# A change to a kernel

A Trainium2 kernel in raw Bass. Each change is traced through the code before it is run; then its result is given, and at the end why.

## The inputs

From the reference program:

~~~python
kernel_name = 'mk_hybrid_d1_jaxref_r8_3eaab5'
~~~

The reference program's inputs, by name, type and shape:

~~~text
L0_attn_a_x: float32 [16, 256, 128]
L0_attn_a_w_qkv: float32 [384, 128]
L0_attn_a_w_out: float32 [128, 128]
L0_attn_b_ln_gamma: float32 [128]
L0_attn_b_ln_beta: float32 [128]
L0_attn_b_W_qkv: float32 [128, 384]
L0_attn_b_b_qkv: float32 [384]
L0_attn_b_W_proj: float32 [128, 128]
L0_attn_b_b_proj: float32 [128]
L0_ffn_cn_w1: float32 [128, 128]
L0_ffn_cn_b1: float32 [128]
L0_ffn_cn_w2: float32 [128, 64]
L0_ffn_cn_b2: float32 [64]
L0_ffn_cn_w3: float32 [64, 32]
L0_ffn_cn_b3: float32 [32]
L0_ffn_cn_w4: float32 [32, 1]
L0_ffn_cn_b4: float32 [1]
L0_ffn_gc_w1: float32 [128, 64]
L0_ffn_gc_b1: float32 [64]
L0_ffn_gc_w2: float32 [64, 32]
L0_ffn_gc_b2: float32 [32]
L0_ffn_gc_w3: float32 [32, 1]
L0_ffn_gc_b3: float32 [1]
L0_ffn_adaptive_range: float32 [1]
~~~

## The kernel

This version passes the check below. Parts that the changes do not touch are left out, as marked.

~~~python
from contextlib import ExitStack
import numpy as np
import concourse.bass as bass
from concourse import mybir
from concourse.alu_op_type import AluOpType as ALU
ACT = mybir.ActivationFunctionType
F32 = mybir.dt.float32
F32R = mybir.dt.float32r
BF16 = mybir.dt.bfloat16
AX = mybir.AxisListType.X
NB, T, D = 16, 256, 128
P = 128
NT = NB * T // P
H, DH = 16, 8
G, HG = 4, 4
GW = HG * DH
SL = 3 * GW
VB = 48
EPS = 1e-5
NEG = -1e30
# ... lines 21 to 26 stand in the diff
    eng.wait_ge(sem, value)
def over_batches(eng, body):
    for b in (0, 1):
        body(b, b % 2, b, 2)
    with eng.Fori(1, NB // 2 - 1) as it:
        body(2 * it, 0, 2, 2)
        body(2 * it + 1, 1, 2, 2)
    for b in (NB - 2, NB - 1):
        body(b, b % 2, 2, NB - 1 - b)
def build(nc, x, w_qkv, w_out, ln_gamma, ln_beta, W_qkv, b_qkv, W_proj, b_proj,
          cn_w1, cn_b1, cn_w2, cn_b2, cn_w3, cn_b3, cn_w4, cn_b4,
          gc_w1, gc_b1, gc_w2, gc_b2, gc_w3, gc_b3, adaptive_range, out):
    with ExitStack() as ctx:
        def sb(name, shape, dt=F32):
# ... lines 41 to 46 stand in the diff
        S["causal_qk"] = sb("causal_qk", [P, 2, P], BF16)
        S["causal_kq"] = sb("causal_kq", [P, 2, P], BF16)
        S["head_rows"] = sb("head_rows", [P, HG])
# ... lines 50 to 56 left out
        S["bproj"] = sb("bproj", [P, D])
        S["gamma"] = sb("gamma", [P, 1])
        S["beta"] = sb("beta", [P, 1])
# ... lines 60 to 66 stand in the diff
        S["cb3"] = sb("cb3", [P, 1])
        S["cb4"] = sb("cb4", [P, 1])
        S["g1"] = sb("g1", [P, D // 2])
        S["g2"] = sb("g2", [D // 2, D // 4])
        S["g3"] = sb("g3", [D // 4, P])
        S["g3c"] = sb("g3c", [D // 4, 1])
        S["gb1"] = sb("gb1", [D // 2, 1])
# ... lines 74 to 83 stand in the diff
        attention(nc, S, "a")
        feed_forward(nc, S, "f", None)
        attention(nc, S, "b")
        feed_forward(nc, S, "s", out)
def setup(nc, S, x, w_qkv, w_out, ln_gamma, ln_beta, W_qkv, b_qkv, W_proj, b_proj,
          cn_w1, cn_b1, cn_w2, cn_b2, cn_w3, cn_b3, cn_w4, cn_b4,
          gc_w1, gc_b1, gc_w2, gc_b2, gc_w3, gc_b3, adaptive_range):
    with ExitStack() as ctx:
        wa = ctx.enter_context(nc.sbuf_tensor("set_wa", [P, 3, D], F32))
        woa = ctx.enter_context(nc.sbuf_tensor("set_woa", [P, D], F32))
        woap = ctx.enter_context(nc.sbuf_tensor("woap", [P, D], F32))
# ... lines 95 to 102 stand in the diff
        x_in, w_in = sem("x_in"), sem("w_in")
        zeroed, shaped, made = sem("zeroed"), sem("shaped"), sem("made")
        permuted, turned = sem("permuted"), sem("turned")
        ctx.enter_context(nc.allow_non_contiguous_dma(reason="a few hundred bias values, once"))
        block = ctx.enter_context(nc.Block())
        X = S["X"]
        tiles = x.rearrange("b (t p) d -> p (b t) d", p=P)
        loads = [
            (wa[:], w_qkv.rearrange("(t p) c -> p t c", p=P)), (woa[:], w_out), (wb[:], W_qkv),
            (S["gamma"][:], ln_gamma.unsqueeze(1)), (S["beta"][:], ln_beta.unsqueeze(1)),
            (S["bproj"][:], b_proj.partition_broadcast(P)),
            (S["w1"][:], cn_w1), (S["w2"][:], cn_w2), (S["g1"][:], gc_w1), (S["g2"][:], gc_w2),
            (S["cb1"][:], cn_b1.unsqueeze(1)), (S["gb1"][:], gc_b1.unsqueeze(1)), (S["gb2"][:], gc_b2.unsqueeze(1)),
            (S["g3c"][:], gc_w3), (S["cb4"][:], cn_b4.partition_broadcast(P)),
            (S["gb3"][:], gc_b3.partition_broadcast(P)), (S["ar"][:], adaptive_range.partition_broadcast(P)),
# ... lines 118 to 136 left out
        def _(sp):
            for n in range(4):
                sp.dma_start(X[:, 8 * n:8 * n + 8, :], tiles[:, 8 * n:8 * n + 8, :]).then_inc(x_in, 16)
            for dst, src in loads[::2]:
                sp.dma_start(dst, src).then_inc(w_in, 16)
            sp.wait_ge(zeroed, 1)
            for dst, src in after_zero:
                sp.dma_start(dst, src).then_inc(w_in, 16)
            sp.wait_ge(x_in, 64)
        @block.scalar
        def _(act):
            for dst, src in loads[1::2]:
                act.dma_start(dst, src).then_inc(w_in, 16)
        @block.gpsimd
        def _(pool):
            g = nc.gpsimd
            g.memset(S["w3"][:], 0.0).then_inc(zeroed, 1)
            g.memset(S["ident"][:], 0.0)
# ... lines 155 to 164 stand in the diff
            g.affine_select(out=mask[:, 0, :], in_=mask[:, 0, :], compare_op=ALU.is_ge, fill=NEG,
                            base=0, pattern=[[-1, P]], channel_multiplier=1)
            g.affine_select(out=mask[:, 1, :], in_=mask[:, 1, :], compare_op=ALU.is_ge, fill=NEG,
# ... lines 168 to 188 stand in the diff
        def _(dve):
            v = nc.vector
            dve.wait_ge(w_in, 16 * NLOAD)
            dve.wait_ge(shaped, 2)
# ... lines 193 to 195 left out
            last.then_inc(permuted, 1)
            v.tensor_reduce(S["head_rows"][:], band[:], AX, ALU.add)
# ... lines 198 to 207 stand in the diff
            for n in range(2):
                v.tensor_copy(S["wqkb"][:, n, :, :].rearrange("p g (s r) -> p g s r", s=3), slots(wb[:, n * D:(n + 1) * D]))
            v.tensor_copy(S["wvb"][:].rearrange("p (w n r) -> p w n r", w=2, n=2),
                          wb[:, 2 * D:3 * D].rearrange("p (n w r) -> p w n r", n=2, w=2))
            dve.wait_ge(turned, 1)
            for n in range(2):
                v.tensor_copy(S["wqka"][:, n, :, :].rearrange("p g (s r) -> p g s r", s=3), slots(ps[:, 0, n * D:(n + 1) * D]))
            v.tensor_copy(S["wva"][:].rearrange("p (w n r) -> p w n r", w=2, n=2),
                          ps[:, 0, 2 * D:3 * D].rearrange("p (n w r) -> p w n r", n=2, w=2))
            v.tensor_copy(S["woa"][:], ps[:, 1, 0:D]).then_inc(made, 1)
            dve.wait_ge(made, 1)
        @block.tensor
        def _(pe):
            pe.wait_ge(w_in, 16 * NLOAD)
            pe.wait_ge(shaped, 2)
            for n in range(3):
                nc.tensor.transpose(ps[:, 0, n * D:(n + 1) * D], wa[:, n, :], S["ident"][:])
            pe.wait_ge(permuted, 1)
            nc.tensor.transpose(ps[:, 1, 0:D], woap[:], S["ident"][:]).then_inc(turned, 1)
def attention(nc, S, ph):
    causal = ph == "a"
    scale = float(np.float32(1) / np.sqrt(DH).astype(np.float32)) if causal else float(DH ** -0.5)
    PW = 384 if causal else 512
    X, ident = S["X"], S["ident"]
    wqk, wv, wo = S["wqk" + ph], S["wv" + ph], S["wo" + ph]
    with ExitStack() as ctx:
        def sb(name, shape, dt=F32):
            return ctx.enter_context(nc.sbuf_tensor(name + "_" + ph, shape, dt))
        def sem(name):
            return ctx.enter_context(nc.semaphore(name + "_" + ph))
        stats = sb("stats", [P, 2, 6])
        mv = sb("mv", [P, 2, 2])
        veps = sb("veps", [P, 2])
        rstd = sb("rstd", [P, 2])
        centred = sb("centred", [P, 2, D])
        xn0 = sb("xn0", [P, 2, D])
        xn = sb("xn", [P, 2, D])
# ... lines 245 to 251 left out
        os_ = sb("os", [P, 2 * T])
        rec = sb("rec", [P, 4 * 2 * HG])
        y = sb("y", [P, 2, D])
        yT = sb("yT", [P, T])
        ps = ctx.enter_context(nc.psum_tensor("ps_" + ph, [P, 8, 512], F32))
        ST = [ps[:, n, :] for n in range(2)]
        MX = [ps[:, 2 + n, :] for n in range(2)]
        O, GEN, TR, TAIL = (ps[:, n, :] for n in range(4, 8))
        xt, vg, gen, mt, mx, st, pv, ot, yt, pj = (sem(n) for n in (
            "xt_b", "vg_b", "gen_u", "mt_u", "mx_h", "st_h", "pv_u", "ot_b", "yt_b", "pj_b"))
        mrow, hi, kmr2, ex, osb, xnt, ytc = (sem(n) for n in ("mrow_u", "hi_u", "km2_u", "ex_h", "osb_b", "xnt_b", "ytc_b"))
        lo, red, mr, yn, res, vxr, lnr = (sem(n) for n in (
            "lo_u", "red_h", "mr_u", "yn_b", "res_b", "vx_b", "ln_b"))
# ... lines 265 to 270 stand in the diff
        @block.gpsimd
        def _(pool):
# ... lines 273 to 279 left out
            def norm(b, k):
                n, final = NORMS * b + k, k == NORMS - 1
                pool.wait_ge(vepsr, n + 1)
                nc.gpsimd.tensor_tensor(rstd[:], veps[:], S["minus_half"][:, 0:2], ALU.pow)
                src = xn0[:] if k else X[:, bass.ds(2 * b, 2), :]
                mean = mv[:, :, 0].unsqueeze(2).broadcast_to([P, 2, D])
                nc.gpsimd.tensor_tensor(centred[:], src, mean, ALU.subtract).then_inc(rsq, 1)
                pool.wait_ge(rsq, n + 1)
                if final:
                    wait(pool, xt, b)
                nc.gpsimd.tensor_tensor((xn if final else xn0)[:], centred[:], rstd[:].unsqueeze(2).broadcast_to([P, 2, D]),
                                        ALU.mult).then_inc(lnr if final else xn0r, 1)
            def mask_k(b, g):
                pool.wait_ge(lo, 4 * b + g + 1)
                nc.gpsimd.tensor_tensor(km[0:SL, g, 0:2, :], qk[0:SL, g, 1, :].bitcast(F32).unsqueeze(1).broadcast_to([SL, 2, T]),
# ... lines 295 to 322 stand in the diff
            def diagonal(bank):
                return bank.rearrange("p (n a k) -> p n a k", n=2, a=2)[:, :, 0, :]
            def turn_x(b):
                wait(pe, lnr, b + 1)
                wait(pe, res, b - 2)
                wait(pe, vxr, b)
                for t in range(2):
                    last = t_.transpose(TAIL[:, t * P:(t + 1) * P], xn[:, t, :], ident[:])
                last.then_inc(xt, 1)
            def make_v(b, par):
                wait(pe, xnt, b + 1)
                wait(pe, ytc, b - 1)
                for t in range(2):
                    last = t_.matmul(TAIL[:, t * P:(t + 1) * P], xnT[:, par, t * P:(t + 1) * P], wv[:], start=True, stop=True)
# ... lines 337 to 401 left out
            def turn_o(b, has_x):
                wait(pe, osb, b + 1)
                wait(pe, res, b)
# ... lines 405 to 470 left out
        def _(act):
            a = nc.scalar
            def copy_xT(b, par):
                act.wait_ge(xt, b + 1)
                if causal:
                    a.activation(xnT[:, par, :], TAIL[:, 0:T], ACT.Identity).then_inc(xnt, 1)
                else:
                    a.activation(xnT[:, par, :], TAIL[:, 0:T], ACT.Identity, bias=S["beta"][:],
                                 scale=S["gamma"][:]).then_inc(xnt, 1)
            def high_parts(b, g):
                act.wait_ge(gen, 4 * b + g + 1)
                if causal:
                    a.activation(qk[0:SL, g, :, :].rearrange("p n t -> p (n t)"), GEN[0:SL, :], ACT.Identity).then_inc(hi, 1)
                else:
                    for n in range(2):
                        last = a.activation(qk[0:SL, g, n, :], GEN[0:SL, n * T:(n + 1) * T], ACT.Identity,
                                            bias=S["bqk"][0:SL, n, g:g + 1])
                    last.then_inc(hi, 1)
            def mask_k(b, g):
                act.wait_ge(lo, 4 * b + g + 1)
                for i in (2, 3):
                    last = a.activation(km[0:SL, g, i, :], qk[0:SL, g, 1, :].bitcast(F32), ACT.Copy,
                                        scale=S["head_rows"][0:SL, i:i + 1])
                last.then_inc(kmr2, 1)
            def max_row(b, g):
                act.wait_ge(mt, 4 * b + g + 1)
                a.activation(qk[SL:P, g, 0, :], TR[SL:P, 0:T], ACT.Identity).then_inc(mrow, 1)
            def exponentials(b, g, i):
                act.wait_ge(st, 16 * b + 4 * g + i + 1)
                a.activation(probs[:, g % 2, i, 0:PW], ST[i % 2][:, 0:PW], ACT.Exp, scale=scale).then_inc(ex, 1)
            def copy_o(b):
                act.wait_ge(pv, 4 * b + 4)
                wait(act, ot, b)
                a.activation(os_[:], O, ACT.Identity).then_inc(osb, 1)
            def copy_yT(b):
                act.wait_ge(yt, b + 1)
                wait(act, pj, b)
                a.activation(yT[:], TAIL[:, 0:T], ACT.Identity).then_inc(ytc, 1)
# ... lines 509 to 540 left out
        def _(dve):
            v = nc.vector
            def source(b, k, t):
                return xn0[:, t, :] if k else X[:, bass.ds(2 * b + t, 1), :].rearrange("p a d -> p (a d)")
            def norm_sums(b, k):
                if k:
                    dve.wait_ge(xn0r, b + 1)
                else:
                    wait(dve, lnr, b)
                for t in range(2):
                    last = v.bn_stats(stats[:, t, :], source(b, k, t))
                last.then_inc(ln_step, 1)
            def norm_moments(b, k):
                for t in range(2):
                    last = v.bn_aggr(mv[:, t, :], stats[:, t, :])
                last.then_inc(ln_step, 1)
                dve.wait_ge(ln_step, 2 * (NORMS * b + k) + 2)
                v.tensor_scalar(veps[:], mv[:, :, 1], EPS, None, ALU.add).then_inc(vepsr, 1)
            def layernorm(b):
                for k in range(NORMS):
                    norm_sums(b, k)
                    dve.wait_ge(ln_step, 2 * (NORMS * b + k) + 1)
# ... lines 563 to 585 left out
            def maxima(b, g, heads):
                for i in heads:
# ... lines 588 to 591 left out
                    else:
                        v.reduce_max(rmax[:, g % 2, i, 0:2], MX[i % 2].rearrange("p (n k) -> p n k", k=T), AX).then_inc(red, 1)
            def spread_maxima(b, g):
# ... lines 595 to 601 left out
                v.tensor_scalar(o, r[:, :, 0:2].rearrange("p i t -> p t i"), -1.0, None, ALU.mult).then_inc(mr, 1)
            def normalise(b):
# ... lines 604 to 606 left out
                if causal:
# ... lines 608 to 614 left out
                wait(dve, yt, b)
                v.tensor_tensor(y[:].rearrange("p t (n d) -> p (t n) d", d=DH), o[:, :, 0:DH],
# ... lines 617 to 624 stand in the diff
                    (b2, g2), (b3, g3) = ((b + (g + n) // G, (g + n) % G) for n in (2, 3))
                    if behind == 2 and g == 0:
# ... lines 627 to 644 stand in the diff
                        spread_maxima(b2, g2)
            for g in range(G):
                v.tensor_copy(km[SL:P, g, :, :], S["max_row"][SL:P, :].unsqueeze(2).broadcast_to([P - SL, HG, T]))
# ... lines 648 to 655 left out
            maxima(0, 1, range(HG))
            spread_maxima(0, 1)
# ... lines 658 to 667 stand in the diff
    with ExitStack() as ctx:
        def sb(name, shape, dt=F32):
# ... lines 670 to 741 stand in the diff
                if j % 2 == 0:
                    wait(pe, g2a, n // 2 - 1)
                r = 64 * (j % 2)
                m_.matmul(H2[j // 2][r:r + 64, :], S["w2"][:], h1[:, j % 2, :], start=True, stop=True).then_inc(h2m, 1)
            def layer3(k, n):
                pe.wait_ge(g2a, 2 * k + n + 1)
                wait(pe, g3a, k)
                m_.matmul(H3[64 * n:64 * n + 64, :], S["w3"][:], h2[:, n, :], start=True, stop=True).then_inc(h3m, 1)
# ... lines 750 to 763 stand in the diff
                    layer3(k - 1, 1)
                layer1(k, 1)
# ... lines 766 to 819 stand in the diff
                wait(act, h2m, n - 1)
                a.activation(h1[:, j % 2, :], H1[j % 2], ACT.Gelu, bias=S["cb1"][:]).then_inc(g1a, 1)
            def gelu2(k, n):
                act.wait_ge(h2m, HB * k + 2 * n + 2)
                wait(act, h3m, 2 * k + n - 1)
                a.activation(h2[:, n, :], H2[n], ACT.Gelu, bias=S["cb2"][:]).then_inc(g2a, 1)
            def gelu3(k):
                act.wait_ge(h3m, 2 * k + 2)
                wait(act, h4m, k)
# ... lines 829 to 946 stand in the diff
          "L0_ffn_cn_w1", "L0_ffn_cn_b1", "L0_ffn_cn_w2", "L0_ffn_cn_b2", "L0_ffn_cn_w3", "L0_ffn_cn_b3",
          "L0_ffn_cn_w4", "L0_ffn_cn_b4", "L0_ffn_gc_w1", "L0_ffn_gc_b1", "L0_ffn_gc_w2", "L0_ffn_gc_b2",
# ... lines 949 to 964 left out
~~~

## The check

Each version is built for the chip and then run in the instruction-level simulator with its race detector on. The run must end, and the outputs must be finite and agree with the reference within bounds. A version can fail by a data race, a semaphore race, a deadlock, NaN or inf, wrong values, a read of memory that it has not written, or a refusal by the build. The simulator fills memory that was never written with NaN and refuses most reads of bytes that still belong to an earlier tile.

## Change 1, to the kernel above

~~~diff
--- before.py
+++ after.py
@@ -21,6 +21,7 @@
 CH = 512
 NCH = NB * T // CH
 CYCLES = 3
+SIGNS = (1.0, -1.0, 1.0)
 def wait(eng, sem, value):
     if isinstance(value, int) and value <= 0:
         return
@@ -41,6 +42,7 @@
             return ctx.enter_context(nc.sbuf_tensor(name, shape, dt))
         S = {}
         S["X"] = sb("X", [P, NT, D])
+        S["N"] = sb("N", [P, NT, D])
         S["ident"] = sb("ident", [P, P])
         S["minus_half"] = sb("minus_half", [P, 4])
         S["ident_h"] = sb("ident_h", [P, P], BF16)
@@ -60,7 +62,7 @@
         S["w1"] = sb("w1", [P, D])
         S["w2"] = sb("w2", [P, D // 2])
         S["w3"] = sb("w3", [P, D // 2])
-        S["w4"] = sb("w4", [P, P])
+        S["w4"] = sb("w4", [P, 4])
         S["w4c"] = sb("w4c", [P, 1])
         S["cb1"] = sb("cb1", [P, 1])
         S["cb2"] = sb("cb2", [P, 1])
@@ -74,10 +76,8 @@
         S["gb2"] = sb("gb2", [D // 4, 1])
         S["gb3"] = sb("gb3", [P, 1])
         S["ar"] = sb("ar", [P, 1])
-        S["ar3"] = sb("ar3", [P, 1])
+        S["ar3"] = sb("ar3", [P, 3])
         S["ar7"] = sb("ar7", [P, 1])
-        S["twist"] = sb("twist", [P, P])
-        S["pick"] = sb("pick", [P, 4, P], F32R)
         setup(nc, S, x, w_qkv, w_out, ln_gamma, ln_beta, W_qkv, b_qkv, W_proj, b_proj,
               cn_w1, cn_b1, cn_w2, cn_b2, cn_w3, cn_b3, cn_w4, cn_b4,
               gc_w1, gc_b1, gc_w2, gc_b2, gc_w3, gc_b3, adaptive_range)
@@ -95,8 +95,7 @@
         wb = ctx.enter_context(nc.sbuf_tensor("set_wb", [P, 3 * D], F32))
         band = ctx.enter_context(nc.sbuf_tensor("band", [P, HG, 4], F32))
         mask = ctx.enter_context(nc.sbuf_tensor("mask", [P, 2, P], F32))
-        pickf = ctx.enter_context(nc.sbuf_tensor("pickf", [P, 4, P], F32))
-        blocks = ctx.enter_context(nc.sbuf_tensor("blocks", [P, 4, GW], F32))
+        blocks = ctx.enter_context(nc.sbuf_tensor("blocks", [P, 4], F32))
         ps = ctx.enter_context(nc.psum_tensor("ps_setup", [P, 2, 512], F32))
         def sem(name):
             return ctx.enter_context(nc.semaphore("set_" + name))
@@ -155,10 +154,8 @@
             g.memset(mask[:], 0.0)
             g.memset(band[:], 1.0)
             g.memset(S["max_row"][:], 0.0)
-            g.memset(pickf[:], 0.0)
             g.memset(blocks[:], 1.0)
-            g.memset(S["minus_half"][:], -0.5)
-            g.memset(S["twist"][:], 0.0).then_inc(zeroed, 1)
+            g.memset(S["minus_half"][:], -0.5).then_inc(zeroed, 1)
             pool.wait_ge(zeroed, 2)
             g.affine_select(out=S["ident"][:], in_=S["ident"][:], compare_op=ALU.not_equal, fill=1.0,
                             base=0, pattern=[[-1, P]], channel_multiplier=1)
@@ -168,21 +165,15 @@
                             base=0, pattern=[[1, P]], channel_multiplier=-1)
             g.affine_select(out=S["max_row"][:], in_=S["max_row"][:], compare_op=ALU.not_equal, fill=1.0,
                             base=-SL, pattern=[[-DH, HG]], channel_multiplier=1)
-            g.affine_select(out=pickf[:], in_=pickf[:], compare_op=ALU.not_equal, fill=1.0,
-                            base=0, pattern=[[-32, 4], [0, P]], channel_multiplier=1)
-            for c0, shift, sign in ((0, 64, 1.0), (32, 64, -1.0), (64, -64, -1.0), (96, -64, 1.0)):
-                g.affine_select(out=S["twist"][:, c0:c0 + 32], in_=S["twist"][:, c0:c0 + 32],
-                                compare_op=ALU.not_equal, fill=sign, base=-(c0 + shift),
-                                pattern=[[-1, 32]], channel_multiplier=1)
             g.affine_select(out=band[:], in_=band[:], compare_op=ALU.is_ge, fill=0.0,
                             base=0, pattern=[[-DH, HG], [-GW, 4]], channel_multiplier=1)
             g.affine_select(out=blocks[:], in_=blocks[:], compare_op=ALU.is_ge, fill=0.0,
-                            base=0, pattern=[[-GW, 4], [0, GW]], channel_multiplier=1).then_inc(shaped, 1)
+                            base=0, pattern=[[-GW, 4]], channel_multiplier=1).then_inc(shaped, 1)
             pool.wait_ge(shaped, 1)
             g.affine_select(out=band[:], in_=band[:], compare_op=ALU.is_ge, fill=0.0,
                             base=DH - 1, pattern=[[DH, HG], [GW, 4]], channel_multiplier=-1)
             g.affine_select(out=blocks[:], in_=blocks[:], compare_op=ALU.is_ge, fill=0.0,
-                            base=GW - 1, pattern=[[GW, 4], [0, GW]], channel_multiplier=-1).then_inc(shaped, 1)
+                            base=GW - 1, pattern=[[GW, 4]], channel_multiplier=-1).then_inc(shaped, 1)
         def slots(v):
             return v.rearrange("p (g r) -> p g r", r=GW).unsqueeze(2).broadcast_to([v.shape[0], G, 3, GW])
         @block.vector
@@ -198,10 +189,10 @@
             v.tensor_copy(S["ident_h"][:], S["ident"][:])
             v.tensor_copy(S["causal_qk"][:], mask[:, 0, :].unsqueeze(1).broadcast_to([P, 2, P]))
             v.tensor_copy(S["causal_kq"][:], mask[:, 1, :].unsqueeze(1).broadcast_to([P, 2, P]))
-            v.tensor_copy(S["pick"][:], pickf[:])
-            v.tensor_scalar(S["w4"][:], blocks[:].rearrange("p j c -> p (j c)"), S["w4c"][:], None, ALU.mult)
+            v.tensor_scalar(S["w4"][:], blocks[:], S["w4c"][:], None, ALU.mult)
             v.tensor_copy(S["g3"][:], S["g3c"][:].broadcast_to([D // 4, P]))
-            v.tensor_scalar(S["ar3"][:], S["ar"][:], 0.3, None, ALU.mult)
+            for n, sign in enumerate(SIGNS):
+                v.tensor_scalar(S["ar3"][:, n:n + 1], S["ar"][:], 0.3 * sign, None, ALU.mult)
             v.tensor_scalar(S["ar7"][:], S["ar"][:], 0.7, None, ALU.mult)
             v.tensor_scalar(S["cb4"][:], S["cb4"][:], 0.5, None, ALU.mult)
             v.tensor_scalar(S["gb3"][:], S["gb3"][:], 0.5, None, ALU.mult)
@@ -265,6 +256,13 @@
         ln_step, max_step, rec_step = sem("ln_step"), sem("max_step"), sem("rec_step")
         vepsr, xn0r = sem("veps_n"), sem("xn0_b")
         filled, rsq, kmr = sem("filled"), sem("rsqrt_n"), sem("km_u")
+        ostats = sb("ostats", [P, 2, 6])
+        omv = sb("omv", [P, 2, 2, 2])
+        oveps = sb("oveps", [P, 2, 2])
+        orstd = sb("orstd", [P, 2, 2])
+        ocentred = sb("ocentred", [P, 2, 2, D])
+        out_step, ovepsr = sem("out_step"), sem("oveps_b")
+        orsq, onr, biased = sem("orsqrt_b"), sem("out_norm_b"), sem("biased_b")
         NORMS = 1 if causal else 2
         REC_STEPS = 1 if causal else 2
         block = ctx.enter_context(nc.Block())
@@ -295,28 +293,45 @@
                                         S["head_rows"][0:SL, 0:2].unsqueeze(2).broadcast_to([SL, 2, T]),
                                         ALU.mult).then_inc(kmr, 1)
             def add_bias(b):
-                pool.wait_ge(res, b + 1)
                 t = X[:, bass.ds(2 * b, 2), :]
-                nc.gpsimd.tensor_tensor(t, t, S["bproj"][:].unsqueeze(1).broadcast_to([P, 2, D]), ALU.add)
+                nc.gpsimd.tensor_tensor(t, t, S["bproj"][:].unsqueeze(1).broadcast_to([P, 2, D]), ALU.add).then_inc(biased, 1)
+            def out_centre(b, par):
+                pool.wait_ge(ovepsr, b + 1)
+                nc.gpsimd.tensor_tensor(orstd[:, par, :], oveps[:, par, :], S["minus_half"][:, 0:2], ALU.pow)
+                mean = omv[:, par, :, 0].unsqueeze(2).broadcast_to([P, 2, D])
+                nc.gpsimd.tensor_tensor(ocentred[:, par], X[:, bass.ds(2 * b, 2), :], mean, ALU.subtract).then_inc(orsq, 1)
+            def out_scale(b, par):
+                nc.gpsimd.tensor_tensor(S["N"][:, bass.ds(2 * b, 2), :], ocentred[:, par],
+                                        orstd[:, par, :].unsqueeze(2).broadcast_to([P, 2, D]), ALU.mult).then_inc(onr, 1)
             def batch(b, par, behind, ahead):
                 for g in range(G):
                     b3, g3 = b + (g + 3) // G, (g + 3) % G
+                    if behind == 2 and g == 2:
+                        pool.wait_ge(orsq, b - 1)
                     if ahead or g < 1:
                         mask_k(b3, g3)
+                    if behind == 2 and g == 1:
+                        out_centre(b - 2, par)
+                    if behind == 2 and g == 2:
+                        out_scale(b - 2, par)
                     if ahead == 2 and g >= G - 1 - NORMS and g < G - 1:
                         norm(b + 2, g - (G - 1 - NORMS))
-                    if behind == 2 and g == 0 and not causal:
-                        add_bias(b - 2)
+                    if ahead == 2 and g == 2 and not causal:
+                        add_bias(b + 2)
             for k in range(NORMS):
                 norm(0, k)
             for g in range(3):
                 mask_k(0, g)
             for k in range(NORMS):
                 norm(1, k)
+            if not causal:
+                add_bias(0)
+                add_bias(1)
             over_batches(pool, batch)
-            if not causal:
-                add_bias(NB - 2)
-                add_bias(NB - 1)
+            for b in (NB - 2, NB - 1):
+                out_centre(b, b % 2)
+                pool.wait_ge(orsq, b + 1)
+                out_scale(b, b % 2)
         @block.tensor
         def _(pe):
             t_ = nc.tensor
@@ -617,8 +632,20 @@
                                 rec[:].unsqueeze(2).broadcast_to([P, 4 * 2 * HG, DH]), ALU.mult).then_inc(yn, 1)
             def add_residual(b):
                 dve.wait_ge(pj, b + 1)
+                if not causal:
+                    dve.wait_ge(biased, b + 1)
                 t = X[:, bass.ds(2 * b, 2), :]
                 v.tensor_tensor(t, TAIL[:, 0:T].rearrange("p (t d) -> p t d", t=2), t, ALU.add).then_inc(res, 1)
+            def out_sums(b):
+                for t in range(2):
+                    last = v.bn_stats(ostats[:, t, :], X[:, bass.ds(2 * b + t, 1), :].rearrange("p a d -> p (a d)"))
+                last.then_inc(out_step, 1)
+            def out_moments(b, par):
+                for t in range(2):
+                    last = v.bn_aggr(omv[:, par, t, :], ostats[:, t, :])
+                last.then_inc(out_step, 1)
+                dve.wait_ge(out_step, 2 * b + 2)
+                v.tensor_scalar(oveps[:, par, :], omv[:, par, :, 1], EPS, None, ALU.add).then_inc(ovepsr, 1)
             def batch(b, par, behind, ahead):
                 more = ahead > 0
                 for g in range(G):
@@ -627,18 +654,26 @@
                         add_residual(b - 2)
                     if more or g < 2:
                         maxima(b2, g2, (0, 1))
+                    if behind == 2 and g == 0:
+                        dve.wait_ge(res, b - 1)
                     if more or g < 1:
                         low_parts(b3, g3)
                     if behind and g == 1:
                         normalise(b - 1)
                     if more and g == 3:
                         copy_v(b + 1, 1 - par)
+                    if behind == 2 and g == 0:
+                        out_sums(b - 2)
+                        dve.wait_ge(out_step, 2 * b - 3)
+                        wait(dve, onr, b - 2)
                     norm = {3 - NORMS: 0, 2: NORMS - 1}.get(g) if ahead == 2 else None
                     if norm is not None:
                         norm_sums(b + 2, norm)
                         dve.wait_ge(ln_step, 2 * (NORMS * (b + 2) + norm) + 1)
                     if more or g < 2:
                         maxima(b2, g2, (2, 3))
+                    if behind == 2 and g == 0:
+                        out_moments(b - 2, par)
                     if norm is not None:
                         norm_moments(b + 2, norm)
                     if more or g < 2:
@@ -658,10 +693,20 @@
             layernorm(1)
             over_batches(dve, batch)
             add_residual(NB - 2)
+            dve.wait_ge(res, NB - 1)
+            out_sums(NB - 2)
             normalise(NB - 1)
+            dve.wait_ge(out_step, 2 * NB - 3)
+            dve.wait_ge(onr, NB - 3)
+            out_moments(NB - 2, 0)
             add_residual(NB - 1)
+            dve.wait_ge(res, NB)
+            out_sums(NB - 1)
+            dve.wait_ge(out_step, 2 * NB - 1)
+            dve.wait_ge(onr, NB - 2)
+            out_moments(NB - 1, 1)
 def feed_forward(nc, S, ph, out):
-    X, ident = S["X"], S["ident"]
+    X, N, ident = S["X"], S["N"], S["ident"]
     TT = CH // P
     HB = NCH // 2
     STEPS = 2 * CYCLES
@@ -670,72 +715,63 @@
             return ctx.enter_context(nc.sbuf_tensor(name + "_" + ph, shape, dt))
         def sem(name):
             return ctx.enter_context(nc.semaphore(name + "_" + ph))
-        o = sb("o", [P, NCH, CH])
-        t = sb("t", [P, NCH, CH])
-        xn = sb("xn", [P, 2, TT, D])
-        stats = sb("stats", [P, TT, 6])
-        mv = sb("mv", [P, 2, TT, 2])
-        veps = sb("veps", [P, 2, TT])
-        rstd = sb("rstd", [P, 2, TT])
+        O1 = sb("O1", [P, NT, D])
+        before, after = (N, O1, N), (O1, N, X)
+        oT = sb("oT", [P, 2, HB, CH])
+        prod = sb("prod", [P, 2, TT, D])
         sums = sb("sums", [P, NB])
-        gh1 = sb("gh1", [D // 2, NB])
-        gh2 = sb("gh2", [D // 4, NB])
-        gate = sb("gate", [P, NB])
-        offs = sb("offs", [P, NB])
-        off = sb("off", [P, 2, 2])
+        gh1 = sb("gh1", [D // 2, NB // 2])
+        gh2 = sb("gh2", [D // 4, NB // 2])
+        gate = sb("gate", [P, 2, NB // 2])
+        offs = sb("offs", [P, 2, NB // 2])
+        off = sb("off", [P, 2, TT * HB, 3])
         h1 = sb("h1", [P, 2, CH])
         h2 = sb("h2", [P, 2, CH])
         h3 = sb("h3", [P, CH])
-        th = sb("th", [P, CH])
-        c = sb("c", [P, CH])
-        chigh = sb("chigh", [P, CH], F32R)
-        clow = sb("clow", [P, CH], F32R)
-        z_o = sb("z_o", [P, 2, CH])
-        z_t = sb("z_t", [P, 2, CH])
+        th = sb("th", [P, TT * HB])
+        cm = sb("cm", [P, TT * HB, 3])
+        c = sb("c", [P, 2, TT * HB, 3])
         ps = ctx.enter_context(nc.psum_tensor("ps_" + ph, [P, 8, CH], F32))
-        H1, H2, BC = [ps[:, n, :] for n in (0, 1)], [ps[:, n, :] for n in (2, 3)], [ps[:, n, :] for n in (4, 5)]
+        H1, H2, TU = [ps[:, n, :] for n in (0, 1)], [ps[:, n, :] for n in (2, 3)], [ps[:, n, :] for n in (4, 5)]
         H3, H4 = ps[:, 6, :], ps[:, 7, :]
-        lnr, ln_step, xt, ocp, tw, tcp = (sem(n) for n in ("ln_c", "ln_step", "xt_c", "o_c", "tw_c", "t_c"))
-        gmm, gact, goff, off_step = (sem(n) for n in ("gate_mm", "gate_act", "offsets", "off_step"))
-        h1m, h2m, h3m, h4m, bcm = (sem(n) for n in ("h1m", "h2m", "h3m", "h4m", "bcm"))
-        g1a, g2a, g3a, tha = (sem(n) for n in ("g1a", "g2a", "g3a", "tha"))
-        c_step, cr, zr, odone = (sem(n) for n in ("c_step", "c_ready", "z_ready", "o_done"))
-        tdone, fin, xdone = sem("t_done"), sem("fin"), sem("x_done")
-        vepsr, rsq = sem("veps_c"), sem("rsqrt_c")
-        stored = sem("stored")
+        turned, gmm, h1m, h2m, h3m, h4m = (sem(n) for n in ("turned", "gate_mm", "h1m", "h2m", "h3m", "h4m"))
+        copied, gact, g1a, g2a, g3a, tha = (sem(n) for n in ("copied", "gate_act", "g1a", "g2a", "g3a", "tha"))
+        goff, off_step, c_step, cr = (sem(n) for n in ("offsets", "off_step", "c_step", "c_ready"))
+        prod_step, updated = sem("prod_step"), sem("updated")
+        based, stored = sem("based"), sem("stored")
         block = ctx.enter_context(nc.Block())
-        def over_chunks(eng, body):
-            for i in range(2):
-                body(i, i % 2)
-            with eng.Fori(1, NCH // 2) as it:
-                body(2 * it, 0)
-                body(2 * it + 1, 1)
+        def tiles_of(buffer, k, j):
+            n = TT * (HB * (k % 2) + j)
+            return buffer[:, n:n + TT, :]
         @block.tensor
         def _(pe):
             m_ = nc.tensor
-            def turn(i, par):
-                wait(pe, lnr, i + 1)
-                wait(pe, ocp, i - 1)
-                for n in range(TT):
-                    last = m_.transpose(H1[par][:, n * P:(n + 1) * P], xn[:, par, n, :], ident[:])
-                last.then_inc(xt, 1)
-                wait(pe, ocp, i + 1)
-                wait(pe, tcp, i - 1)
-                m_.matmul(H2[par], S["twist"][:], o[:, bass.ds(i, 1), :].rearrange("p a n -> p (a n)"),
-                          start=True, stop=True).then_inc(tw, 1)
-            over_chunks(pe, turn)
-            m_.matmul(H3[0:D // 2, 0:NB], S["g1"][:], sums[:], start=True, stop=True).then_inc(gmm, 1)
-            pe.wait_ge(gact, 1)
-            m_.matmul(H3[0:D // 4, 0:NB], S["g2"][:], gh1[:], start=True, stop=True).then_inc(gmm, 1)
-            pe.wait_ge(gact, 2)
-            m_.matmul(H3[:, 0:NB], S["g3"][:], gh2[:], start=True, stop=True).then_inc(gmm, 1)
-            pe.wait_ge(gact, 3)
-            pe.wait_ge(tcp, NCH)
+            def turn(k, j):
+                n = HB * k + j
+                wait(pe, updated, HB * (k - 2) + j + 1 if k >= 2 else 0)
+                wait(pe, copied, n - 1)
+                src = tiles_of(before[k // 2], k, j)
+                for q in range(TT):
+                    last = m_.transpose(TU[n % 2][:, q * P:(q + 1) * P], src[:, q, :], ident[:])
+                last.then_inc(turned, 1)
+            def gate_layer(blk, layer):
+                cols = NB // 2
+                if layer == 0:
+                    pe.wait_ge(copied, HB * (blk + 1))
+                    wait(pe, tha, blk)
+                    m_.matmul(H4[0:D // 2, 0:cols], S["g1"][:], sums[:, cols * blk:cols * (blk + 1)], start=True,
+                              stop=True).then_inc(gmm, 1)
+                elif layer == 1:
+                    pe.wait_ge(gact, 3 * blk + 1)
+                    m_.matmul(H4[0:D // 4, 0:cols], S["g2"][:], gh1[:], start=True, stop=True).then_inc(gmm, 1)
+                else:
+                    pe.wait_ge(gact, 3 * blk + 2)
+                    m_.matmul(H4[:, 0:cols], S["g3"][:], gh2[:], start=True, stop=True).then_inc(gmm, 1)
             def layer1(k, j):
                 n = HB * k + j
-                wait(pe, odone, HB * (k - 2) + j + 1 if k >= 2 else 0)
+                pe.wait_ge(copied, n + 1)
                 wait(pe, g1a, n - 1)
-                m_.matmul(H1[j % 2], S["w1"][:], o[:, HB * (k % 2) + j, :], start=True, stop=True).then_inc(h1m, 1)
+                m_.matmul(H1[j % 2], S["w1"][:], oT[:, k % 2, j, :], start=True, stop=True).then_inc(h1m, 1)
             def layer2(k, j):
                 n = HB * k + j
                 pe.wait_ge(g1a, n + 1)
@@ -750,14 +786,13 @@
             def layer4(k):
                 pe.wait_ge(g3a, k + 1)
                 wait(pe, tha, k)
-                m_.matmul(H4, S["w4"][:], h3[:], start=True, stop=True).then_inc(h4m, 1)
-            def spread(k, j):
-                n = HB * k + j
-                if j == 0:
-                    pe.wait_ge(cr, k + 1)
-                wait(pe, zr, n - 1)
-                m_.matmul(BC[j % 2], S["pick"][:, j, :], chigh[:], start=True, stop=False)
-                m_.matmul(BC[j % 2], S["pick"][:, j, :], clow[:], start=False, stop=True).then_inc(bcm, 1)
+                if k < 2:
+                    pe.wait_ge(gact, 3 * (k + 1))
+                for q in range(TT):
+                    last = m_.matmul(H4[:, HB * q:HB * (q + 1)], h3[:, q * P:(q + 1) * P], S["w4"][:], start=True, stop=True)
+                last.then_inc(h4m, 1)
+            for j in range(HB):
+                turn(0, j)
             for k in range(STEPS):
                 layer1(k, 0)
                 if k:
@@ -766,54 +801,50 @@
                 if k:
                     layer4(k - 1)
                 layer2(k, 0)
+                if k < 2:
+                    gate_layer(k, 0)
                 layer1(k, 2)
-                if k:
-                    spread(k - 1, 0)
                 layer2(k, 1)
+                if k < 2:
+                    gate_layer(k, 1)
                 layer1(k, 3)
-                if k:
-                    spread(k - 1, 1)
+                if k < STEPS - 1:
+                    turn(k + 1, 0)
                 layer2(k, 2)
-                if k:
-                    spread(k - 1, 2)
+                if k < 2:
+                    gate_layer(k, 2)
+                if k < STEPS - 1:
+                    turn(k + 1, 1)
                 layer3(k, 0)
                 layer2(k, 3)
-                if k:
-                    spread(k - 1, 3)
-            k = STEPS - 1
-            layer3(k, 1)
-            layer4(k)
-            pe.wait_ge(g1a, HB * STEPS)
-            def turn_back(n):
-                pe.wait_ge(odone, HB * (STEPS - 2) + n + 1)
-                wait(pe, xdone, n - 1)
-                for q in range(TT):
-                    last = m_.transpose(H1[n % 2][:, q * P:(q + 1) * P], o[:, n, q * P:(q + 1) * P], ident[:])
-                last.then_inc(fin, 1)
-            for j in range(HB):
-                turn_back(j)
-                spread(k, j)
-            for j in range(HB):
-                turn_back(HB + j)
+                if k < STEPS - 1:
+                    turn(k + 1, 2)
+                    turn(k + 1, 3)
+            layer3(STEPS - 1, 1)
+            layer4(STEPS - 1)
         @block.scalar
         def _(act):
             a = nc.scalar
-            def copies(i, par):
-                act.wait_ge(xt, i + 1)
-                for n in range(2):
-                    last = a.activation(o[:, bass.ds(i, 1), n * T:(n + 1) * T].rearrange("p a n -> p (a n)"),
-                                        H1[par][:, n * T:(n + 1) * T], ACT.Identity,
-                                        accum_out=sums[:, bass.ds(2 * i + n, 1)])
-                last.then_inc(ocp, 1)
-                act.wait_ge(tw, i + 1)
-                a.activation(t[:, bass.ds(i, 1), :].rearrange("p a n -> p (a n)"), H2[par], ACT.Identity).then_inc(tcp, 1)
-            over_chunks(act, copies)
-            act.wait_ge(gmm, 1)
-            a.activation(gh1[:], H3[0:D // 2, 0:NB], ACT.Gelu, bias=S["gb1"][:], scale=1.0 / T).then_inc(gact, 1)
-            act.wait_ge(gmm, 2)
-            a.activation(gh2[:], H3[0:D // 4, 0:NB], ACT.Gelu, bias=S["gb2"][:]).then_inc(gact, 1)
-            act.wait_ge(gmm, 3)
-            a.activation(gate[:], H3[:, 0:NB], ACT.Tanh, bias=S["gb3"][:], scale=0.5).then_inc(gact, 1)
+            def copy(k, j):
+                n = HB * k + j
+                act.wait_ge(turned, n + 1)
+                wait(act, h1m, HB * (k - 2) + j + 1 if k >= 2 else 0)
+                if k < 2:
+                    for m in range(2):
+                        last = a.activation(oT[:, k % 2, j, m * T:(m + 1) * T], TU[n % 2][:, m * T:(m + 1) * T],
+                                            ACT.Identity, accum_out=sums[:, 2 * n + m:2 * n + m + 1])
+                else:
+                    last = a.activation(oT[:, k % 2, j, :], TU[n % 2], ACT.Identity)
+                last.then_inc(copied, 1)
+            def gate_activation(blk, layer):
+                cols = NB // 2
+                act.wait_ge(gmm, 3 * blk + layer + 1)
+                if layer == 0:
+                    a.activation(gh1[:], H4[0:D // 2, 0:cols], ACT.Gelu, bias=S["gb1"][:], scale=1.0 / T).then_inc(gact, 1)
+                elif layer == 1:
+                    a.activation(gh2[:], H4[0:D // 4, 0:cols], ACT.Gelu, bias=S["gb2"][:]).then_inc(gact, 1)
+                else:
+                    a.activation(gate[:, blk, :], H4[:, 0:cols], ACT.Tanh, bias=S["gb3"][:], scale=0.5).then_inc(gact, 1)
             def gelu1(k, j):
                 n = HB * k + j
                 act.wait_ge(h1m, n + 1)
@@ -829,118 +860,104 @@
                 a.activation(h3[:], H3, ACT.Gelu, bias=S["cb3"][:]).then_inc(g3a, 1)
             def tanh(k):
                 act.wait_ge(h4m, k + 1)
-                wait(act, cr, k)
-                a.activation(th[:], H4, ACT.Tanh, bias=S["cb4"][:], scale=0.5).then_inc(tha, 1)
+                wait(act, c_step, k)
+                a.activation(th[:], H4[:, 0:TT * HB], ACT.Tanh, bias=S["cb4"][:], scale=0.5).then_inc(tha, 1)
+            for j in range(HB):
+                copy(0, j)
             for k in range(STEPS):
                 gelu1(k, 0)
                 if k:
-                    gelu2(k - 1, 1)
                     gelu3(k - 1)
                 gelu1(k, 1)
                 if k:
                     tanh(k - 1)
+                if k < 2:
+                    gate_activation(k, 0)
                 gelu1(k, 2)
+                if k < 2:
+                    gate_activation(k, 1)
                 gelu1(k, 3)
+                if k < 2:
+                    gate_activation(k, 2)
+                if k < STEPS - 1:
+                    copy(k + 1, 0)
                 gelu2(k, 0)
-            k = STEPS - 1
-            gelu2(k, 1)
-            gelu3(k)
-            tanh(k)
+                if k < STEPS - 1:
+                    copy(k + 1, 1)
+                    copy(k + 1, 2)
+                gelu2(k, 1)
+                if k < STEPS - 1:
+                    copy(k + 1, 3)
+            gelu3(STEPS - 1)
+            tanh(STEPS - 1)
         @block.vector
         def _(dve):
             v = nc.vector
-            def source(i, n):
-                return X[:, bass.ds(TT * i + n, 1), :].rearrange("p a d -> p (a d)")
-            def norm_sums(i):
-                for n in range(TT):
-                    last = v.bn_stats(stats[:, n, :], source(i, n))
-                last.then_inc(ln_step, 1)
-            def norm_moments(i, par):
-                for n in range(TT):
-                    last = v.bn_aggr(mv[:, par, n, :], stats[:, n, :])
-                last.then_inc(ln_step, 1)
-                dve.wait_ge(ln_step, 2 * i + 2)
-                v.tensor_scalar(veps[:, par, :], mv[:, par, :, 1], EPS, None, ALU.add).then_inc(vepsr, 1)
-            def norm_apply(i, par):
-                dve.wait_ge(rsq, i + 1)
-                wait(dve, xt, i - 1)
-                for n in range(TT):
-                    last = v.tensor_scalar(xn[:, par, n, :], source(i, n), mv[:, par, n, 0:1], rstd[:, par, n:n + 1],
-                                           ALU.subtract, ALU.mult)
-                last.then_inc(lnr, 1)
-            def norm(i, par):
-                norm_sums(i)
-                dve.wait_ge(ln_step, 2 * i + 1)
-                if not (isinstance(i, int) and i == 0):
-                    norm_apply(i - 1, 1 - par)
-                norm_moments(i, par)
-            over_chunks(dve, norm)
-            norm_apply(NCH - 1, 1)
-            dve.wait_ge(gact, 3)
-            v.tensor_scalar(offs[:], gate[:], S["ar7"][:], 0.1, ALU.mult, ALU.add).then_inc(off_step, 1)
-            dve.wait_ge(off_step, 1)
-            for j in range(HB):
-                r = slice(32 * j, 32 * j + 32)
-                last = v.tensor_copy(off[r, :, :], offs[r, :].rearrange("p (a j h) -> p a j h", a=2, j=HB)[:, :, j, :])
-            last.then_inc(goff, 1)
-            dve.wait_ge(goff, 1)
+            def offsets(blk):
+                dve.wait_ge(gact, 3 * (blk + 1))
+                v.tensor_scalar(offs[:, blk, :], gate[:, blk, :], S["ar7"][:], 0.1, ALU.mult, ALU.add).then_inc(off_step, 1)
+                dve.wait_ge(off_step, blk + 1)
+                batch_of = offs[:, blk, :].rearrange("p (j h) -> p h j", h=2).unsqueeze(2).broadcast_to([P, 2, TT // 2, HB])
+                for n, sign in enumerate(SIGNS):
+                    last = v.tensor_scalar(off[:, blk, :, n].rearrange("p (h l j) -> p h l j", h=2, j=HB), batch_of,
+                                           sign, None, ALU.mult)
+                last.then_inc(goff, 1)
             def coupling(k):
                 dve.wait_ge(tha, k + 1)
-                for n in range(2):
-                    last = v.tensor_scalar(c[:, n * T:(n + 1) * T], th[:, n * T:(n + 1) * T], S["ar3"][:],
-                                           off[:, k % 2, n:n + 1], ALU.mult, ALU.add)
-                last.then_inc(c_step, 1)
-                dve.wait_ge(c_step, 2 * k + 1)
-                wait(dve, bcm, HB * k)
-                v.tensor_copy(chigh[:], c[:]).then_inc(c_step, 1)
-                dve.wait_ge(c_step, 2 * k + 2)
-                v.tensor_tensor(clow[:], c[:], chigh[:].bitcast(F32), ALU.subtract).then_inc(cr, 1)
+                v.tensor_tensor(cm[:], th[:].unsqueeze(2).broadcast_to([P, TT * HB, 3]),
+                                S["ar3"][:].unsqueeze(1).broadcast_to([P, TT * HB, 3]), ALU.mult).then_inc(c_step, 1)
+                dve.wait_ge(c_step, k + 1)
+                if k < 2:
+                    dve.wait_ge(goff, k + 1)
+                v.tensor_tensor(c[:, k % 2], cm[:], off[:, k % 2], ALU.add).then_inc(cr, 1)
             def update(k, j):
-                n, q = HB * k + j, HB * (k % 2) + j
-                again = k < STEPS - 2
-                dve.wait_ge(bcm, n + 1)
-                wait(dve, tdone, HB * (k - 2) + j + 1 if k >= 2 else 0)
-                z = v.tensor_tensor(z_t[:, j % 2, :], BC[j % 2], t[:, q, :], ALU.mult)
-                if again:
-                    wait(dve, tdone, n - 1)
-                    z = v.tensor_tensor(z_o[:, j % 2, :], BC[j % 2], o[:, q, :], ALU.mult)
-                z.then_inc(zr, 1)
-                dve.wait_ge(zr, n + 1)
-                v.tensor_tensor(o[:, q, :], o[:, q, :], z_t[:, j % 2, :], ALU.add).then_inc(odone, 1)
-            dve.wait_ge(tcp, NCH)
-            for k in range(1, STEPS):
-                coupling(k - 1)
-                for j in range(HB):
-                    update(k - 1, j)
-            def add(n):
-                dve.wait_ge(fin, n + 1)
-                x = X[:, TT * n:TT * (n + 1), :].rearrange("p a d -> p (a d)")
-                v.tensor_tensor(x, H1[n % 2], x, ALU.add).then_inc(xdone, 1)
-            k = STEPS - 1
-            coupling(k)
-            for j in range(HB):
-                add(j)
-                update(k, j)
-            for j in range(HB):
-                add(HB + j)
+                n = HB * k + j
+                src = tiles_of(before[k // 2], k, j)
+                cj = c[:, k % 2].rearrange("p (q j) s -> p q j s", j=HB)[:, :, j, :]
+                if j == 0:
+                    dve.wait_ge(cr, k + 1)
+                for half in range(2):
+                    this, other = slice(64 * half, 64 * half + 64), slice(64 - 64 * half, 128 - 64 * half)
+                    last = v.tensor_tensor(prod[:, j % 2, :, this].rearrange("p q (s r) -> p q s r", s=2),
+                                           src[:, :, other].rearrange("p q (s r) -> p q s r", s=2),
+                                           cj[:, :, half:half + 2].unsqueeze(3).broadcast_to([P, TT, 2, D // 4]), ALU.mult)
+                last.then_inc(prod_step, 1)
+            def finish(k, j):
+                n = HB * k + j
+                dst = tiles_of(after[k // 2], k, j)
+                dve.wait_ge(prod_step, n + 1)
+                if k // 2 == CYCLES - 1:
+                    dve.wait_ge(based, n - HB * (STEPS - 2) + 1)
+                    base = dst
+                else:
+                    base = tiles_of(before[k // 2], k, j)
+                v.tensor_tensor(dst, base, prod[:, j % 2], ALU.add).then_inc(updated, 1)
+            for k in range(STEPS):
+                if k < 2:
+                    offsets(k)
+                coupling(k)
+                update(k, 0)
+                for j in range(1, HB):
+                    if k * HB + j >= 2:
+                        dve.wait_ge(updated, HB * k + j - 1)
+                    update(k, j)
+                    finish(k, j - 1)
+                finish(k, HB - 1)
         @block.gpsimd
         def _(pool):
-            def inverse_root(i, par):
-                pool.wait_ge(vepsr, i + 1)
-                nc.gpsimd.tensor_tensor(rstd[:, par, :], veps[:, par, :], S["minus_half"][:, 0:TT], ALU.pow).then_inc(rsq, 1)
-            over_chunks(pool, inverse_root)
-            for k in range(STEPS - 2):
+            for k in (STEPS - 2, STEPS - 1):
                 for j in range(HB):
-                    q = HB * (k % 2) + j
-                    pool.wait_ge(zr, HB * k + j + 1)
-                    nc.gpsimd.tensor_tensor(t[:, q, :], t[:, q, :], z_o[:, j % 2, :], ALU.subtract).then_inc(tdone, 1)
+                    pool.wait_ge(updated, HB * (k - 2) + j + 1)
+                    x = tiles_of(X, k, j)
+                    nc.gpsimd.tensor_tensor(x, x, tiles_of(before[CYCLES - 1], k, j), ALU.add).then_inc(based, 1)
         if out is not None:
             tiles = out.rearrange("b (t p) d -> p (b t) d", p=P)
             @block.sync
             def _(sp):
-                for n in range(NCH):
-                    sp.wait_ge(xdone, n + 1)
-                    sp.dma_start(tiles[:, TT * n:TT * (n + 1), :], X[:, TT * n:TT * (n + 1), :]).then_inc(stored, 16)
+                for k in (STEPS - 2, STEPS - 1):
+                    for j in range(HB):
+                        sp.wait_ge(updated, HB * k + j + 1)
+                        sp.dma_start(tiles_of(tiles, k, j), tiles_of(X, k, j)).then_inc(stored, 16)
                 sp.wait_ge(stored, 16 * NCH)
 INPUTS = ["L0_attn_a_x", "L0_attn_a_w_qkv", "L0_attn_a_w_out", "L0_attn_b_ln_gamma", "L0_attn_b_ln_beta",
           "L0_attn_b_W_qkv", "L0_attn_b_b_qkv", "L0_attn_b_W_proj", "L0_attn_b_b_proj",
~~~

### Trace

1. Diff, in order.
 - Constants: `SIGNS` added.
 - Buffers: `S["N"]` [P,32,128] added, `w4` becomes [P,4], `ar3` [P,3], `twist`/`pick` removed.
 - Setup: `blocks` becomes [P,4], `pickf` is removed, and the second `zeroed` increment moves to the `minus_half` memset.
 - Attention Pool: `add_bias` runs before the residual and raises `biased`; `out_centre`/`out_scale` write N.
 - Attention Vector: `out_sums`/`out_moments` added with `out_step`, `ovepsr`, and waits on `onr`.
 - Feed-forward: `oT`, `prod`, `O1`, `cm`, `c`; banks TU 4-5, and H4 shared by gate and layer 4; PE, ACT, DVE, Pool and SP orders rewritten.

2. Setup. `zeroed` still reaches 2: w3, then `minus_half`. The two selects on `blocks` keep p-32j>=0 and 31-p+32j>=0, so column j is 1 on partitions 32j..32j+31. `w4` is that mask times `w4c`. The second `shaped` increment precedes the Vector read. `ar3` columns are 0.3·ar·(1,-1,1). Nothing printed still reads `pick` or `twist`.

3. Bias moved early: can Pool overwrite X before its layernorm has read it? Phase b has NORMS=2. Pool runs `norm(b+2,0)` at g=1, which reads X after `vepsr` (so after Vector's bn_stats), and waits on `rsq`. At g=2 `norm(b+2,1)` reads only `xn0`; then `add_bias(b+2)` writes. Batches 0 and 1 are biased before the loop, and b+2 reaches 15 at b=13. The residual waits `biased >= b+1`; one Pool increment per batch makes this exact. The write is ordered on both sides.

4. Output norm counts. Batch b handles c=b-2. `wait_ge(res, b-1)` is c+1, after the residual. `out_step` 2b-3 is 2c+1, and inside the moments 2c+2. c=0 gives 1 and 2; c=5 gives 11 and 12; c=15 gives 31 and 32. `ostats` is rewritten only after the previous bn_aggr was awaited. In the loop Vector waits `onr >= c`; at the tail 13 for c=14 and 14 for c=15, which is c-1. Is the weaker tail unsafe? `omv`, `oveps`, `orstd` and `ocentred` have two slots, and slot c%2 was last used by c-2, whose scale gives onr=c-1. The weaker value is sufficient.

5. Cycle between Pool and Vector? Vector at batch b g=0 needs `out_scale(b-3)`, issued by Pool in batch b-1 g=2, behind `mask_k(b,1)`, which needs `low_parts(b,1)` from Vector batch b-1 g=2. All earlier. Pool's `out_centre(b-2)` at g=1 needs `ovepsr` b-1, raised by Vector at g=0. Pool waits `orsq >= b-1` before scaling, so the pow result and the centred data have landed. The tail follows the same order. No cycle appears.

6. Feed-forward PE/ACT order, k=0. Turns 0..3 alternate with copies (`copied >= n-1`). L1(0,0), L1(0,1), L2(0,0), gate0 (`copied>=4`), L1(0,2), L2(0,1), gate1 (`gact>=1`), L1(0,3), T(1,0), L2(0,2), gate2, T(1,1), L3(0,0), L2(0,3), T(1,2), T(1,3). ACT: g1(0,0), g1(0,1), ga0, g1(0,2), ga1, g1(0,3), ga2, copy(1,0), g2(0,0), copy(1,1), copy(1,2). L3(0,0) needs `g2a>=1`, issued before copy(1,1); copy(1,2) needs turned 7, from T(1,2) after L3(0,0). T(1,3) needs copied 6. Every wait is met.

7. k=1. L4(0) needs g3a 1 and gact 3, both earlier. Gate0(1) needs tha 1: ACT does g1(1,1) (h1m 6, h2m 4) then tanh(0) (h4m 1). T(2,0) needs updated 1, from Vector step 0, which needs gact 3 and tha 1 only. Vector's `offsets(1)` needs gact 6, from gate2(1) behind T(2,0); updated 1 came earlier. Iteration 5 issues no turns, and the tail is L3(5,1), L4(5), against gelu3, tanh. No deadlock.

8. PSUM banks. The Trainium skill's page "PSUM — Partial Sum Buffer" says two engines on one bank and quadrant at once collide. H4: gate layers wait on `gact` for the previous read, gate0(1) waits `tha>=1`, L4(1) waits `gact>=6`, later L4(k) wait `tha>=k`. TU[n%2] waits copy n-2. H3 waits g3a. The four layer-4 matmuls with start=True clear one another's bits, but each is a complete product in disjoint columns, so nothing is lost.

9. Layer-4 layout. `lhsT=h3[:, qP:(q+1)P]` and rhs `w4` [128,4] give tokens on partitions and columns 4q+j. `off` is laid out (h l j) with q=2h+l, and `offs` column 2j+h is the batch of chunk j. They agree; `cj` picks (q, j) the same way.

10. Rotation algebra. The old twist gave rows 0-31 +o[64..95], 32-63 -o[96..127], 64-95 -o[0..31], 96-127 +o[32..63]. New half 0 uses signs c[0:2]=(+,-) on features 64..127; half 1 uses c[1:3]=(-,+) on 0..63. Identical. `c` is sign·(0.3·ar·th+offs), also identical.

11. Could `update(k,0)` overwrite `prod[0]` while `finish(k-1,2)` reads it? No direct `updated` wait stands there. Yet `coupling(k)` is issued later on Vector, and its multiply's `c_step` and then `cr` completions are awaited first. The PSUM page calls Vector's queue strict FIFO, so those later completions cover it. For j=1 the wait is 4k, for j=3 it is 4k+2; each covers finish n-2. `finish` waits `prod_step >= n+1`.

12. N and O1 swap. k=2 reads O1, written at k=0; T(2,j) waits updated j+1, and tanh(2) follows all four turns, ordering Vector's own reads. finish(2,j) overwrites N after T(0,j) was copied. For k=4,5 Pool waits updated 9..16, adds N to X, and raises `based` 1..8; `finish` waits n-15, also 1..8. `th` waits `c_step>=k`, and `cm` is protected by `cr`. SP waits updated 17..24, then stored 128.

13. Legality and space. Product operands have partition plus three free dims; all start on partition 0. Feed-forward swaps `o`, `t` (32 KiB) and others for `O1`, `oT` (32 KiB) plus 4 KiB `prod`; N adds 16 KiB while `pick`, `twist` and most of `w4` leave. Growth is small. Gate matmuls read `sums` columns already copied: 0:8 after 4 copies, 8:16 after 8.

14. Weighing. No fault was found. The riskiest new access is the rewrite of `prod[0]` at each step's start, closed by `dve.wait_ge(cr, k + 1)` behind later Vector work; next is the early bias, closed by the `rsq` wait. The unseen attention lines leave some residual risk. The forecast is a pass.

Verdict before the run: it passes the check (chance of passing: 85 in 100).

### Result

The version passed the check.

## Why change 1 passed

A near version failed with a data race:

~~~text
RaceCondition: Single-core race (core 0)
WRITE(omv_a) without proper synchronization with prior op READ(omv_a) which is Pool instruction #178, but this WRITE is only synchronized with Pool instructions through #176.
Prior Instruction I-378 :  PL TensorTensor out=[dt.float32@ocentred_a_set+256:[[512, 128], [1, 256]]] in=[dt.float32@X_set+3328:[[4096, 128], [1, 256]], dt.float32@omv_a_set+4:[[8, 128], [2, 2], [0, 128]]] op=AluOpType.subtract  update:S[orsqrt_b_a]++1
Current Instruction I-3232 : DVE BNStatsAggregate wait:S[out_step_a]>=31 out=[dt.float32@omv_a_set+4:[[8, 128], [1, 2]]] in=[dt.float32@ostats_a_set:[[12, 128], [1, 6]]] 
~~~

From that version to this one (the hunks that bear on the fault; 7 others are left out):

~~~diff
--- before.py
+++ after.py
@@ -688,11 +694,15 @@
             over_batches(dve, batch)
             add_residual(NB - 2)
+            dve.wait_ge(res, NB - 1)
             out_sums(NB - 2)
             normalise(NB - 1)
             dve.wait_ge(out_step, 2 * NB - 3)
+            dve.wait_ge(onr, NB - 3)
             out_moments(NB - 2, 0)
             add_residual(NB - 1)
+            dve.wait_ge(res, NB)
             out_sums(NB - 1)
             dve.wait_ge(out_step, 2 * NB - 1)
+            dve.wait_ge(onr, NB - 2)
             out_moments(NB - 1, 1)
 def feed_forward(nc, S, ph, out):
~~~

The tightest place is the reuse of the two-slot `omv` in the Vector tail. `out_moments(NB - 1, 1)` writes slot 1, which batch 13 used last. Pool's `out_centre(13)` reads that slot as the mean.

`dve.wait_ge(onr, NB - 2)` waits for 14. The 14th increment is `out_scale(13)`, which Pool issues after `pool.wait_ge(orsq, b - 1)` at b = 15, also 14. The centring has therefore completed before the write.

The near version lacked this line and `dve.wait_ge(onr, NB - 3)`; the two waits on `res` in the hunk are on a semaphore which Vector itself raises, and therefore do not order Pool. The message shows the gap left by the missing `NB - 2` wait. The writer is the `BNStatsAggregate` with `out_step_a>=31`, which is 2·16 - 1 and so batch 15. The reader is the Pool subtract on `X_set+3328`; 3328 / 128 = 26, the first tile of batch 13. Both touch `omv_a_set+4`, slot 1. Vector was ordered only through Pool #176, and the read is #178.

Waiting on `out_step` orders only Vector's own statistics; it says nothing of Pool. Inside the loop, `wait(dve, onr, b - 2)` covers reuse, and the printed hunk does not touch it. Its last value, at b = 15, is 13.

The deciding rule comes from the code's slot count and the message: a slot is rewritten only after its last reader on another engine is awaited. The wait `NB - 3` before batch 14's write repeats the 13 that the loop in this version has already awaited at b = 15, so it adds no ordering here; the near run was reported at batch 15's write, which needs 14.

The trace in hindsight. The forecast was right. Step 4 decided it: it asked whether the tail's 13 and 14 suffice and closed it by slot, since batch c reuses the slot of c-2, whose scale makes `onr` c-1. Recounted: 13 for batch 14, 14 for batch 15. 

Step 14 ranked `prod[0]` as riskiest, while the near run points to `omv`. Step 11 infers completion from strict FIFO, which the PSUM page states for queues only; the pass settles this for the simulator, not for the chip. The pass likewise settles the early bias and the space total, which step 13 did not form. Step 14 left the hidden attention lines open.

To carry over. When a pipelined loop gains a peeled tail that refills a two-slot buffer read by another engine, check that the tail also waits for the reader of batch c-2, not only for its own engine's step semaphore.
